# A change to a kernel

A Trainium2 kernel in raw Bass. Each change is traced through the code before it is run; then its result is given, and at the end why.

## The inputs

From the reference program:

~~~python
kernel_name = 'mk_prb_d1_jaxref_r8_7be27f'
_drawn_inputs = setup_inputs
def setup_inputs(seed: int=0):
    np.random.seed(seed)
    _w = jnp.asarray
    def _L0_attn_setup():
        import jax, jax.numpy as jnp
        import numpy as np
        N, L, D_IN, H, HD, D_OUT = (4, 256, 128, 16, 64, 128)
        DIM = H * HD
        key = jax.random.key(seed)
        ks = jax.random.split(key, 5)
        s_in = 1.0 / np.sqrt(D_IN)
        s_d = 1.0 / np.sqrt(DIM)
        return {'data': jax.random.normal(ks[0], (N, L, D_IN), jnp.float32), 'W_qkv': jax.random.uniform(ks[1], (D_IN, 3 * DIM), jnp.float32, -s_in, s_in), 'b_qkv': jax.random.uniform(ks[2], (3 * DIM,), jnp.float32, -s_in, s_in), 'W_out': jax.random.uniform(ks[3], (DIM, D_OUT), jnp.float32, -s_d, s_d), 'b_out': jax.random.uniform(ks[4], (D_OUT,), jnp.float32, -s_d, s_d)}
    _L0_attn_in = _L0_attn_setup()
    def _L0_ffn_setup():
        import jax, jax.numpy as jnp
        import numpy as np
        from jax import lax
        T, B, I, M, O = (32, 64, 128, 128, 128)
        def _xavier(key, shape):
            fan_out, fan_in = shape
            limit = float(np.sqrt(6.0 / (fan_in + fan_out)))
            return jax.random.uniform(key, shape, jnp.float32, -limit, limit)
        key = jax.random.key(seed)
        ks = jax.random.split(key, 9)
        x = jax.random.normal(ks[0], (T, B, I), jnp.float32)
        return {'x': x, 'wf': _xavier(ks[1], (M, I)), 'uf': _xavier(ks[2], (M, M)), 'bf': jnp.zeros((M,), jnp.float32), 'wi': _xavier(ks[3], (M, I)), 'ui': _xavier(ks[4], (M, M)), 'bi': jnp.zeros((M,), jnp.float32), 'wc': _xavier(ks[5], (M, I)), 'uc': _xavier(ks[6], (M, M)), 'bc': jnp.zeros((M,), jnp.float32), 'wo': _xavier(ks[7], (O, I)), 'uo': _xavier(ks[8], (O, M)), 'bo': jnp.zeros((O,), jnp.float32), 'in_c': jnp.zeros((M,), jnp.float32)}
    _L0_ffn_in = _L0_ffn_setup()
    _d = {'L0_attn_data': _L0_attn_in['data'], 'L0_attn_W_qkv': _L0_attn_in['W_qkv'], 'L0_attn_b_qkv': _L0_attn_in['b_qkv'], 'L0_attn_W_out': _L0_attn_in['W_out'], 'L0_attn_b_out': _L0_attn_in['b_out'], 'L0_ffn_wf': _L0_ffn_in['wf'], 'L0_ffn_uf': _L0_ffn_in['uf'], 'L0_ffn_bf': _L0_ffn_in['bf'], 'L0_ffn_wi': _L0_ffn_in['wi'], 'L0_ffn_ui': _L0_ffn_in['ui'], 'L0_ffn_bi': _L0_ffn_in['bi'], 'L0_ffn_wc': _L0_ffn_in['wc'], 'L0_ffn_uc': _L0_ffn_in['uc'], 'L0_ffn_bc': _L0_ffn_in['bc'], 'L0_ffn_wo': _L0_ffn_in['wo'], 'L0_ffn_uo': _L0_ffn_in['uo'], 'L0_ffn_bo': _L0_ffn_in['bo'], 'L0_ffn_in_c': _L0_ffn_in['in_c']}
    _x0 = _d['L0_attn_data']
    _d['L0_attn_data'] = jax.random.normal(jax.random.fold_in(jax.random.key(seed), 1), (8, 512, 128), dtype=_x0.dtype)
    del _x0
    return _d
def setup_inputs(seed=0):
    import zlib
    import numpy as np
    out = dict(_drawn_inputs(seed))
    spreads = {'L0_ffn_bf': (0.0, 0.736),
     'L0_ffn_bi': (0.0, 0.698),
     'L0_ffn_bc': (0.0, 0.1),
     'L0_ffn_bo': (0.0, 0.1),
     'L0_ffn_in_c': (0.0, 0.8)}
    factors = {'L0_attn_W_qkv': 3.775, 'L0_attn_b_out': 3.666}
    for name, (base, spread) in spreads.items():
        noise = np.random.default_rng([zlib.crc32(name.encode()), seed]).standard_normal(out[name].shape)
        drawn = base * np.exp(spread * noise) if base else spread * noise
        out[name] = jnp.asarray(drawn.astype(out[name].dtype))
    for name, factor in factors.items():
        out[name] = (out[name] * factor).astype(out[name].dtype)
    return out
~~~

## The kernel

This version passes the check below. Parts that the changes do not touch are left out, as marked.

~~~python
import concourse.bass as bass
from concourse import mybir
from contextlib import ExitStack
def build_block(nc, data, W_qkv, b_qkv, W_out, b_out, wf, uf, bf, wi, ui, bi, wc, uc, bc, wo, uo, bo, in_c, out):
    f32 = mybir.dt.float32
    f32r = mybir.dt.float32r
    ALU = mybir.AluOpType
    ACT = mybir.ActivationFunctionType
    AX = mybir.AxisListType
    P = 128
    N, L, D = data.shape
    DIM = W_qkv.shape[1] // 3
    PAIRS = DIM // P
    HD = P // 2
    TB = L // P
    SCALE = float(HD) ** -0.5
# ... lines 17 to 21 left out
    OWN = [slice(0, HD), slice(HD, P)]
    AUX = [slice(0, 1), slice(HD, HD + 1)]
    data_t = data.rearrange("n (b p) d -> p n b d", p=P)
# ... lines 25 to 29 left out
    with ctx:
        def sb(name, shape, dt=f32):
            return ctx.enter_context(nc.sbuf_tensor(name, shape, dt))
        def sem(name):
            return ctx.enter_context(nc.semaphore(name))
        ident = sb("ident", [P, P])
        ones = sb("ones", [P, HD])
        bcol = sb("bcol", [P, 32])
        bhalf = sb("bhalf", [P, 2])
        bfin = sb("bfin", [P, 1])
        probs = sb("probs", [P, 2, 2, TB, L])
        XH = sb("XH", [P, 2, L], f32r)
        XL = sb("XL", [P, 2, L], f32r)
        WH = sb("WH", [P, 3 * DIM], f32r)
        WL = sb("WL", [P, 3 * DIM], f32r)
# ... lines 45 to 47 left out
        VALL = sb("VALL", [P, TB, DIM])
# ... lines 49 to 54 left out
        MROW = sb("MROW", [P, 2, 2, L], f32r)
# ... lines 56 to 67 left out
        RES = sb("RES", [P, TB, D])
        XN = sb("XN", [P, 3, TB, D])
# ... lines 70 to 76 left out
        TT = sb("TT", [P, 2, 32])
        epst = sb("epst", [P, 1])
        spare = sb("spare", [P, 2])
        stats = sb("stats", [P, N, TB, 6])
        std = sb("std", [P, N, TB])
        mv = sb("mv", [P, N, TB, 2])
        rstd = sb("rstd", [P, N, TB])
# ... lines 84 to 86 left out
        def x_raw(n):
            if n < 3:
                return XN[:, n, :, :]
            return (blocks_of(OT[:, :]), blocks_of(TG[:, :]), RES[:, :, :], blocks_of(U[:, 2, :]),
                    blocks_of(U[:, 3, :]))[n - 3]
        x_store = nc.dram_tensor("x_store", [N, 2, P, L], f32, kind="Internal").ap()
        W_raw = probs[:, 0, :, :, :].rearrange("p a b l -> p (a b l)")[:, 0:3 * DIM]
# ... lines 94 to 99 left out
        st = ctx.enter_context(nc.psum_tensor("st", [P, 2, 2, L], f32))
        mx = ctx.enter_context(nc.psum_tensor("mx", [P, 2, L], f32))
        pv = ctx.enter_context(nc.psum_tensor("pv", [P, L], f32))
        misc = ctx.enter_context(nc.psum_tensor("misc", [P, L], f32))
        first_v = [pv[:, :], misc[:, :], pv[:, :], misc[:, :]]
        first_q = [st[:, 0, 0, :], st[:, 1, 0, :], pv[:, :], st[:, 0, 0, :]]
        first_k = [st[:, 0, 1, :], st[:, 1, 1, :], misc[:, :], st[:, 0, 1, :]]
        folded = st[:, 0, 0, 0:1]
        q_banks, k_banks = [st[:, 0, 0, :], st[:, 1, 0, :]], [st[:, 0, 1, :], st[:, 1, 1, :]]
        value_banks = [pv[:, :], misc[:, :]]
        GATES = (1, 0, 2)
        gate_banks = [misc[:, :], mx[:, 0, :], mx[:, 1, :]]
        def x_bank(n):
            return pv[:, :] if n else mx[:, 0, :]
        w_banks = [pv[:, :], misc[:, :]]
# ... lines 115 to 121 stand in the diff
                                                             sem("bias_fold"), sem("bias_fin"))
        gw_tr, gw_raw, gw_hi, gw_lo = sem("gw_tr"), sem("gw_raw"), sem("gw_hi"), sem("gw_lo")
# ... lines 124 to 130 stand in the diff
            sem("h_done"), sem("ht_done"))
        q_done, k_done, v_done, den_done, o_done, tr_done = (
            sem("q_done"), sem("k_done"), sem("v_done"), sem("den_done"), sem("o_done"), sem("tr_done"))
        st_done, mx_done, pv_done = sem("st_done"), sem("mx_done"), sem("pv_done")
        v_evac, q_hi, k_hi, exp_done, pv_evac, o_evac = (
            sem("v_evac"), sem("q_hi"), sem("k_hi"), sem("exp_done"),
            sem("pv_evac"), sem("o_evac"))
        q_lo, k_lo, red_done, tt_done, den_used, r16_done, rd_done, out_done = (
            sem("q_lo"), sem("k_lo"), sem("red_done"), sem("tt_done"), sem("den_used"), sem("r16_done"),
            sem("rd_done"), sem("out_done"))
        sum_part, sum_done, norm_done, last_norm = sem("sum_part"), sem("sum_done"), sem("norm_done"), sem("last_norm")
        d_m, d_r = [sem("d_m_even"), sem("d_m_odd")], sem("d_r")
        out_turned = sem("out_turned")
        wo_hi, wo_lo, ah_done, al_done = sem("wo_hi"), sem("wo_lo"), sem("ah_done"), sem("al_done")
        ld_again = [sem("ld_again6"), sem("ld_again7")]
        d_store, d_last, d_first = [sem("d_store_even"), sem("d_store_odd")], sem("d_last"), sem("d_first")
        early_in, early_turned, early_done, early_out = sem("early_in"), sem("early_turned"), sem("early_done"), sem("early_out")
        four_done, four_turned, four_inverted = sem("four_done"), sem("four_turned"), sem("four_inverted")
        d_xs, d_res, out_rows = sem("d_xs"), sem("d_res"), sem("out_rows")
        def wait(eng, s, value):
            if not (isinstance(value, int) and value <= 0):
                eng.wait_ge(s, value)
        def fours(n, j):
            return STRETCHES * n + j + 1
        def joined(s):
            return U[:, s % 4, :]
        def placed(n, s):
            return (STRETCHES * n + s // 2 + 1) * 64
        def cell_step(n, j):
            return STRETCHES * n + j if isinstance(n, int) and n < 2 else N
        def batches(eng, step):
            step(0, True, False)
            step(1, False, False)
# ... lines 164 to 183 stand in the diff
                sp.dma_start(x_store[n, 1, :, :], XL[:, n % 2, :].bitcast(f32)).then_inc(d_store[n % 2], 16)
            def load_x(n, hi, lo, landed):
                for i in range(2):
                    if not isinstance(n, int) or n % 2 == i:
                        sp.wait_ge(d_store[i], 32 * (n // 2 + 1) if isinstance(n, int) else 32 * (N // 2))
                sp.dma_start(hi.bitcast(f32), x_store[n, 0, :, :]).then_inc(landed, 16)
                sp.dma_start(lo.bitcast(f32), x_store[n, 1, :, :]).then_inc(landed, 16)
            def spread_divisors(n, j):
                sp.wait_ge(four_inverted, fours(n, j) - 1)
                sp.sem_inc(passed_sp, 1)
                for a in range(2):
                    for to, of, count in ((0, 0, 32), (32, 0, 64), (96, 32, 32)):
                        sp.dma_start(RX[to:to + count, a, :],
                                     R4[HD * a + of:HD * a + of + count, :]).then_inc(d_r, 16)
            def place_max(t, s):
# ... lines 199 to 215 stand in the diff
                        for i in range(2):
                            sp.wait_ge(xn_done, TB * (4 + i))
                            sp.dma_start(x_later[i], data_t[:, 6 + i, :, :]).then_inc(ld_again[i], 16)
                    if 0 < cell_step(n, j) < N:
                        store_x(cell_step(n, j))
                    if not (first and j == 0):
                        spread_divisors(n, j)
                    if j == 0 and cell_step(n, j) == N:
                        sp.wait_ge(state_done, N + 1)
                        if last:
                            load_x(0, XH[:, 1, :], XL[:, 1, :], d_first)
                        load_x(n - 1, XH[:, 0, :], XL[:, 0, :], d_last)
                    if cell_step(n, j) == 4:
                        sp.wait_ge(xn_done, TB * 6)
# ... lines 230 to 232 left out
                    if not (last and j == 3):
                        place_max(8 * n + 2 * j + 2, 2 * j + 2)
# ... lines 235 to 241 left out
                    if j == 1 and not last:
# ... lines 243 to 246 left out
                        load_x(n + 1, XSH[:, :], XSL[:, :], d_xs)
                    if not (last and j == 3):
                        place_max(8 * n + 2 * j + 3, 2 * j + 3)
# ... lines 250 to 258 left out
            sp.dma_start(RES[:, :, :], data_t[:, N - 1, :, :]).then_inc(d_res, 16)
# ... lines 260 to 262 left out
            sp.wait_ge(early_out, 64)
        @block.gpsimd
        def _(pool):
            nc.gpsimd.memset(ident[:, :], 0.0).then_inc(id0, 1)
            pool.wait_ge(id0, 1)
            nc.gpsimd.affine_select(out=ident[:, :], in_=ident[:, :], compare_op=ALU.not_equal, fill=1.0, base=0,
                                    pattern=[[-1, P]], channel_multiplier=1).then_inc(id1, 1)
            nc.gpsimd.memset(ones[:, :], 1.0).then_inc(ones_set, 1)
            pool.wait_ge(ones_set, 1)
            nc.gpsimd.memset(MROW[:, :, :].bitcast(f32), 0.0).then_inc(pads_set, 1)
            nc.gpsimd.memset(ONEROW[:, :].bitcast(f32), 0.0).then_inc(pads_set, 1)
            pool.wait_ge(pads_set, 2)
            nc.gpsimd.memset(NM[:, :, :], 0.0).then_inc(pads_nm, 1)
            for h in range(2):
# ... lines 277 to 285 stand in the diff
                if n >= 6:
                    pool.wait_ge(ld_again[n - 6], 16)
                source = x_raw(n) if n < 6 else x_later[n - 6]
                for b in range(TB):
                    nc.gpsimd.tensor_scalar(XN[:, n % 3, b, :], source[:, b, :], mv[:, n, b, 0:1], rstd[:, n, b:b + 1],
                                            ALU.subtract, ALU.mult).then_inc(xn_done, 1)
            def lo_gates(k):
                pool.wait_ge(gw_raw, k + 1)
                pool.wait_ge(gw_hi, k + 1)
                nc.gpsimd.tensor_tensor(gwL[:, 4 * k:4 * k + 4, :], gw_half[k], gwH[:, 4 * k:4 * k + 4, :],
# ... lines 296 to 301 stand in the diff
            def normalise(t, s):
                pool.wait_ge(rd_done, t + 1)
                pool.wait_ge(pv_evac, t + 1)
                nc.gpsimd.tensor_tensor(joined(s), joined(s), RD[:, s % 2, :], ALU.mult).then_inc(norm_done, 1)
            def lo_out(t, s):
                pool.wait_ge(ah_done, t + 1)
                nc.gpsimd.tensor_tensor(AL[:, s % PAIRS, :], joined(s), AH[:, s % PAIRS, :],
                                        ALU.subtract).then_inc(al_done, 1)
            def first_sum(n, j, t, s):
                pool.wait_ge(exp_done, 4 * t + 2)
                wait(pool, four_done, fours(n, j) - 1)
                e = probs[:, s % 2, :, :, :]
                nc.gpsimd.tensor_tensor(PSUMK[:, s % 2, :, :], e[:, :, 0, :], e[:, :, 1, :], ALU.add).then_inc(sum_part, 1)
            def second_sum(t, s):
# ... lines 316 to 324 left out
            def step(n, first, last):
                for j in range(STRETCHES):
# ... lines 327 to 341 left out
                    if first and j == 0:
                        pool.wait_ge(wo_hi, 1)
                        nc.gpsimd.tensor_tensor(WOL[:, :, :], WO[:, :, :], WOH[:, :, :], ALU.subtract).then_inc(wo_lo, 1)
            batches(pool, step)
        @block.scalar
        def _(act):
            act.dma_start(brow[0:3 * PAIRS, :], b_qkv.rearrange("(c r) -> c r", r=P)).then_inc(ld_b, 16)
            for i, v in enumerate((b_out, bf, bi, bc, bo, in_c)):
                act.dma_start(brow[B_OUT + i:B_OUT + i + 1, :], v.rearrange("(a r) -> a r", a=1)).then_inc(ld_b, 16)
            act.wait_ge(eps_set, 1)
            nc.scalar.activation(spare[:, 0:1], epst[:, :], ACT.Sqrt)
            def deviation(n0, n1):
                act.wait_ge(bn_done, TB * n1)
                nc.scalar.activation(std[:, n0:n1, :], mv[:, n0:n1, :, 1], ACT.Sqrt, bias=epst[:, :]).then_inc(std_done, 1)
            def hi_x(n):
                act.wait_ge(xt_done, n + 1)
                if n >= 2:
                    act.wait_ge(d_store[n % 2], 32 * (n // 2))
# ... lines 360 to 367 stand in the diff
                if g == 2:
                    act.wait_ge(state_done, r + 1)
                nc.scalar.activation(tg[:, :] if g == 2 else gate_banks[k], gate_banks[k], ACT.Tanh,
                                     bias=bcol[:, B_C:B_C + 1] if g == 2 else bhalf[:, g:g + 1],
                                     scale=1.0 if g == 2 else 0.5).then_inc(t_done, 1)
            def hi_state(r):
                act.wait_ge(state_done, r + 1)
                nc.scalar.copy(DH[:, :], state[:, :]).then_inc(state_hi, 1)
            def tanh_h(count, out=OT):
                act.wait_ge(h_done, count)
                nc.scalar.activation(out[:, :], misc[:, :], ACT.Tanh, bias=bcol[:, B_O:B_O + 1]).then_inc(ht_done, 1)
            def hi_q(t, s, source):
                act.wait_ge(q_done, t + 1)
                wait(act, st_done, 4 * t - 12)
                nc.scalar.activation(QH[:, s % 4, :], source, ACT.Identity,
                                     bias=bcol[:, s % PAIRS:s % PAIRS + 1]).then_inc(q_hi, 1)
            def hi_k(t, s, source):
                act.wait_ge(k_done, t + 1)
                wait(act, st_done, 4 * t - 12)
                nc.scalar.activation(KH[:, s % 4, :], source, ACT.Identity,
                                     bias=bcol[:, PAIRS + s % PAIRS:PAIRS + s % PAIRS + 1]).then_inc(k_hi, 1)
            def evac_v(projected, half, tb, source):
                act.wait_ge(v_done, projected)
                nc.scalar.copy(VALL[:, tb, half * L:(half + 1) * L], source).then_inc(v_evac, 1)
            def evac_pv(t, s):
                act.wait_ge(pv_done, t + 1)
                wait(act, al_done, t - 3)
                if isinstance(t, int) and t == 2:
                    act.wait_ge(bn_done, TB * N)
                nc.scalar.copy(joined(s), value_banks[s % 2]).then_inc(pv_evac, 1)
            def hi_out(n, t, s):
# ... lines 399 to 401 left out
                nc.scalar.copy(AH[:, s % PAIRS, :], joined(s)).then_inc(ah_done, 1)
# ... lines 403 to 405 left out
                    wait(act, pv_done, t - 1)
                    wait(act, sum_done, t - 1)
                nc.scalar.activation(probs[:, s % 2, :, u, :], st[:, u % 2, :, :], ACT.Exp,
                                     scale=SCALE).then_inc(exp_done, 1)
            def hi_gates(k):
                act.wait_ge(gw_tr, k + 1)
                nc.scalar.mul(gw_half[k], w_banks[k].rearrange("p (w m) -> p w m", m=P),
                              0.5 if k else 1.0).then_inc(gw_raw, 1)
                nc.scalar.mul(gwH[:, 4 * k:4 * k + 4, :], w_banks[k].rearrange("p (w m) -> p w m", m=P),
                              0.5 if k else 1.0).then_inc(gw_hi, 1)
            deviation(0, 1)
            hi_weights(0)
            hi_x(0)
# ... lines 419 to 437 stand in the diff
                    evac_v(6 + t, 1 if j < 2 else 0, 2 * (j % 2) + k, value_banks[k])
            def step(n, first, last):
                for j in range(STRETCHES):
                    s, t, r = 2 * j, 8 * n + 2 * j, cell_step(n, j)
                    ahead = not (last and j >= 2)
                    if not (first and j == 0):
                        evac_pv(t - 1, s - 1)
                    if not (first and j < 2):
                        hi_out(n, t - 3, s - 3)
                    if first and j == 0:
                        hi_q(2, 2, first_q[2])
                    exps(t, s, 0)
                    if first and j == 0:
                        hi_k(2, 2, first_k[2])
                    for u in range(1, TB):
                        exps(t, s, u)
                    if first and j == 0:
                        hi_q(3, 3, first_q[3])
                        hi_k(3, 3, first_k[3])
                        evac_values(t, j)
                        act.wait_ge(gw_lo, 2)
                    for u in range(TB):
                        exps(t + 1, s + 1, u)
                    if ahead:
                        if not (first and j == 0):
                            evac_values(t, j)
                        for k in range(2):
                            hi_q(t + 4 + k, s + 4 + k, q_banks[k])
                            hi_k(t + 4 + k, s + 4 + k, k_banks[k])
# ... lines 467 to 476 left out
                    if last and j == 2:
                        act.wait_ge(out_turned, N - 1)
                        tanh_h(N)
                    evac_pv(t, s)
                    if first and j == 0:
                        act.wait_ge(ld_wo, 16)
                        nc.scalar.copy(WOH[:, :, :], WO[:, :, :]).then_inc(wo_hi, 1)
                    elif not (last and j == 3):
                        hi_out(n, t - 2, s - 2)
                    if first and j == 1:
                        deviation(3, N)
            batches(act, step)
        @block.vector
# ... lines 490 to 496 stand in the diff
                for b in range(TB):
                    dve.wait_ge(bn_part, TB * n + b + 1)
                    nc.vector.bn_aggr(mv[:, n, b, :], stats[:, n, b, :]).then_inc(bn_done, 1)
            def moments(n):
                spread(n)
                aggregate(n)
            def half_moments(n, half):
                spread(n, (2 * half, 2 * half + 1))
                if half:
                    aggregate(n)
            def invert(k, n0, n1):
                dve.wait_ge(std_done, k + 1)
                nc.vector.reciprocal(rstd[:, n0:n1, :], std[:, n0:n1, :]).then_inc(rstd_done, 1)
            def standardise(n):
                dve.wait_ge(rstd_done, 1)
                for b in range(TB):
# ... lines 513 to 521 stand in the diff
            def lo_state(r):
                dve.wait_ge(state_hi, r + 1)
                nc.vector.tensor_tensor(DL[:, :], state[:, :], DH[:, :], ALU.subtract).then_inc(state_lo, 1)
            def forget(r):
                dve.wait_ge(t_done, 3 * r + 2)
                dve.wait_ge(state_done, r + 1)
                nc.vector.scalar_tensor_tensor(mx[:, 0, :], mx[:, 0, :], 1.0, state[:, :], ALU.add, ALU.mult).then_inc(ab_done, 1)
            def admit(r):
                dve.wait_ge(t_done, 3 * r + 3)
                nc.vector.scalar_tensor_tensor(tg[:, :], misc[:, :], 1.0, tg[:, :], ALU.add, ALU.mult).then_inc(ab_done, 1)
            def update(r):
                dve.wait_ge(ab_done, 2 * r + 2)
                nc.vector.scalar_tensor_tensor(state[:, :], mx[:, 0, :], 0.5, tg[:, :], ALU.mult, ALU.add).then_inc(state_done, 1)
            def lo_k(t, s, source):
                dve.wait_ge(k_hi, t + 1)
                nc.vector.scalar_tensor_tensor(KL[:, s % 4, :], source,
                                               bcol[:, PAIRS + s % PAIRS:PAIRS + s % PAIRS + 1],
                                               KH[:, s % 4, :], ALU.add, ALU.subtract).then_inc(k_lo, 1)
            def lo_q(t, s, source):
                dve.wait_ge(q_hi, t + 1)
                nc.vector.scalar_tensor_tensor(QL[:, s % 4, :], source, bcol[:, s % PAIRS:s % PAIRS + 1],
                                               QH[:, s % 4, :], ALU.add, ALU.subtract).then_inc(q_lo, 1)
            def maxima(t, s, b):
                if b == 0:
                    wait(dve, tt_done, t - 1)
                dve.wait_ge(mx_done, 4 * t + b + 1)
                nc.vector.tensor_reduce(NM[:, s % 2, 0:2 * TB].rearrange("p (h b) -> p h b", h=2)[:, :, b],
                                        mx[:, :, :], AX.X, ALU.max, negate=True).then_inc(red_done, 1)
            def turn_max(n, t, s):
                dve.wait_ge(red_done, 4 * t + 4)
                wait(dve, d_m[s % 2], placed(n, s) - 64)
                nc.vector.transpose(TT[:, s % 2, :], NM[:, s % 2, :]).then_inc(tt_done, 1)
            def divisors(t, s, source, count):
                r = RD[:, s % 2, :]
                dve.wait_ge(den_done, count)
                wait(dve, norm_done, t - 1)
                nc.vector.transpose(r, source).then_inc(den_used, 1)
                dve.wait_ge(den_used, count)
                nc.vector.reciprocal(R16[:, :], r.rearrange("p (c j) -> p c j", j=32)[:, :, 0]).then_inc(r16_done, 1)
                dve.wait_ge(r16_done, count)
# ... lines 562 to 577 left out
            def join(n, last=False):
                dve.wait_ge(o_done, n + 1)
                if isinstance(n, int) and n == 0:
                    dve.wait_ge(xn_done, TB * 7)
                    nc.vector.tensor_scalar(OT[:, :], mx[:, 1, :], bfin[:, :], None, ALU.add).then_inc(o_evac, 1)
                else:
                    dve.wait_ge(ht_done, n + 1 if isinstance(n, int) else n)
                    nc.vector.scalar_tensor_tensor(OT[:, :], (mx[:, 0, :] if last else mx[:, 1, :]), bfin[:, :], OT[:, :], ALU.add,
                                                   ALU.add).then_inc(o_evac, 1)
            def turn_out(n):
                dve.wait_ge(o_evac, n + 1)
                if isinstance(n, int) and n == 0:
                    dve.wait_ge(xn_done, TB * N)
                nc.vector.transpose(turned, OT[:, :]).then_inc(out_turned, 1)
            def finish(n):
                dve.wait_ge(out_turned, n + 1)
                dve.wait_ge(d_res, 64 * n + 64)
                nc.vector.tensor_tensor(resid, turned.rearrange("p (j c) -> p j c", c=32), resid, ALU.add).then_inc(out_done, 1)
            def add_early():
                dve.wait_ge(ht_done, N - 2)
                nc.vector.transpose(turned, tg[:, :]).then_inc(early_turned, 1)
                dve.wait_ge(early_turned, 1)
                dve.wait_ge(early_in, 64)
                nc.vector.tensor_tensor(early, turned.rearrange("p (j c) -> p j c", c=32), early, ALU.add).then_inc(early_done, 1)
# ... lines 602 to 614 stand in the diff
            lo_q(0, 0, first_q[0])
            maxima(0, 0, 1)
            lo_k(0, 0, first_k[0])
            maxima(0, 0, 2)
            invert(1, 1, 3)
            lo_q(1, 1, first_q[1])
            maxima(0, 0, 3)
            turn_max(0, 0, 0)
            lo_k(1, 1, first_k[1])
            maxima(1, 1, 0)
            dve.wait_ge(bias_fold, 1)
            nc.vector.tensor_tensor(bfin[:, :], folded, bcol[:, B_OUT:B_OUT + 1], ALU.add).then_inc(bias_fin, 1)
            maxima(1, 1, 1)
            lo_state(0)
            maxima(1, 1, 2)
            lo_q(2, 2, first_q[2])
            maxima(1, 1, 3)
            turn_max(0, 1, 1)
            lo_k(2, 2, first_k[2])
            def step(n, first, last):
                for j in range(STRETCHES):
# ... lines 636 to 640 left out
                    if first and j == 0:
                        maxima(2, 2, 0)
                        lo_q(3, 3, first_q[3])
                        lo_k(3, 3, first_k[3])
                        maxima(2, 2, 1)
                        moments(3)
# ... lines 647 to 649 left out
                    elif coming:
                        for b in range(TB):
# ... lines 652 to 655 left out
                    if coming:
                        for b in range(TB):
# ... lines 658 to 686 left out
                    if last and j == 3:
                        for k in range(2):
                            normalise(t - 2 + k, s - 2 + k)
                        divisors(t, s, mx[:, 1, :], 1)
# ... lines 691 to 705 left out
        def _(pe):
# ... lines 707 to 711 left out
            def turn_x(n):
                pe.wait_ge(xn_done, TB * n + TB)
                for b in range(TB):
                    last = nc.tensor.transpose(x_bank(n)[:, b * P:(b + 1) * P], XN[:, n % 3, b, :], ident[:, :])
# ... lines 716 to 725 left out
            def project(n, s, column, done, dst):
                nn = n + s // PAIRS
                c = slice(column + (s % PAIRS) * P, column + (s % PAIRS) * P + P)
                product(dst[:, :], [(WH[:, c], XH[:, nn % 2, :]), (WL[:, c], XH[:, nn % 2, :]),
                                     (WH[:, c], XL[:, nn % 2, :])]).then_inc(done, 1)
# ... lines 731 to 742 left out
            def project_pair(s, k, t, slots):
                groups = []
                for column, dst in ((0, q_banks[k]), (DIM, k_banks[k])):
                    c = slice(column + (s % PAIRS) * P, column + (s % PAIRS) * P + P)
                    groups.append((dst, [(WH[:, c], XSH), (WL[:, c], XSH), (WH[:, c], XSL)]))
# ... lines 748 to 752 left out
            def project_values(t, j, slots, staged):
                half, tb = 1 if j < 2 else 0, 2 * (j % 2)
                c = slice(2 * DIM + half * L, 2 * DIM + (half + 1) * L)
                groups = []
                for k in range(2):
                    b = slice((tb + k) * P, (tb + k + 1) * P)
                    groups.append((value_banks[k], [(XSH[:, b], WH[:, c]), (XSL[:, b], WH[:, c]), (XSH[:, b], WL[:, c])]))
                if 0 in slots:
                    wait(pe, pv_evac, t)
                    if j == 2:
                        pe.wait_ge(d_xs, staged)
# ... lines 764 to 766 left out
            def project_v(half, tb, hi=XSH, lo=XSL, dst=misc):
                c = slice(2 * DIM + half * L, 2 * DIM + (half + 1) * L)
                b = slice(tb * P, (tb + 1) * P)
                product(dst[:, :], [(hi[:, b], WH[:, c]), (lo[:, b], WH[:, c]),
                                    (hi[:, b], WL[:, c])]).then_inc(v_done, 1)
            def score_maxima(t, s, b):
                if b == 0:
                    pe.wait_ge(q_hi, t + 1)
                    pe.wait_ge(k_hi, t + 1)
                wait(pe, red_done, 4 * t + b)
                for h in range(2):
                    last = nc.tensor.matmul(mx[:, h, :], QH[OWN[h], s % 4, b * P:(b + 1) * P], KH[OWN[h], s % 4, :],
                                            start=True, stop=True)
                last.then_inc(mx_done, 1)
            def scores(n, t, s, u, parts=range(4)):
                b = slice(u * P, (u + 1) * P)
# ... lines 783 to 785 left out
                for i in parts:
# ... lines 787 to 791 left out
                    else:
                        if u == 0:
                            pe.wait_ge(d_m[s % 2], placed(n, s))
                        for h in range(2):
                            last = nc.tensor.matmul(st[:, u % 2, h, :], ONEROW[OWN[h], :], MROW[OWN[h], s // 2 % 2, s % 2, :],
                                                    start=False, stop=True)
                        last.then_inc(st_done, 1)
            def values(n, t, s, blocks=range(TB)):
                for kb in blocks:
                    for h in range(2):
                        last = nc.tensor.matmul(value_banks[s % 2][OWN[h], :],
                                                VALL[:, kb, s * P + h * HD:s * P + (h + 1) * HD],
                                                probs[:, s % 2, h, kb, :], start=(kb == 0), stop=(kb == TB - 1))
                    if kb == TB - 1:
# ... lines 806 to 831 left out
                    last.then_inc(o_done, 1)
            def turn_out(n):
                pe.wait_ge(o_evac, n + 1)
                for b in range(TB):
                    last = nc.tensor.transpose(misc[:, b * P:(b + 1) * P], OT[:, b * P:(b + 1) * P], ident[:, :])
                last.then_inc(tr_done, 1)
            def turn_gates(k):
                pe.wait_ge(ld_w, 16 * 8)
                for i in range(4):
                    last = nc.tensor.transpose(w_banks[k][:, i * P:(i + 1) * P], w_raw[:, 4 * k + i, :], ident[:, :])
                last.then_inc(gw_tr, 1)
            def fold(pairs):
                for c in pairs:
                    last = nc.tensor.matmul(folded, WO[:, c, :], bcol[:, B_V + c:B_V + c + 1], start=(c == 0),
# ... lines 846 to 854 stand in the diff
            pe.wait_ge(wl_done[1], 1)
            project(0, 0, DIM, k_done, first_k[0])
# ... lines 857 to 882 stand in the diff
                    if k == 1:
                        pe.wait_ge(red_done, evacuated)
                    recurrence(GATES[k], XH[:, r % 2, :], XL[:, r % 2, :], gate_done, r, gate_banks[k])
            def step(n, first, last):
                for j in range(STRETCHES):
                    s, t, r = 2 * j, 8 * n + 2 * j, cell_step(n, j)
                    ahead = not (last and j >= 2)
                    coming = not (last and j == 3)
                    if first and j == 0:
                        score_maxima(1, 1, 0)
                        fold((5, 6, 7))
                        pe.wait_ge(q_lo, 2)
                        pe.wait_ge(k_lo, 2)
                        scores(0, 0, 0, 1, (0, 1, 2))
                        score_maxima(1, 1, 1)
                        pe.wait_ge(bias_fin, 1)
# ... lines 899 to 910 stand in the diff
                        scores(0, 0, 0, 3)
                        score_maxima(2, 2, 0)
                        pe.wait_ge(exp_done, 3)
                        project(0, 3, 0, q_done, first_q[3])
# ... lines 915 to 920 stand in the diff
                        pe.wait_ge(q_lo, 4)
                        pe.wait_ge(k_lo, 4)
                        scores(0, 1, 1, 0)
                        score_maxima(2, 2, 2)
                        scores(0, 1, 1, 1)
                        score_maxima(2, 2, 3)
                        scores(0, 1, 1, 2)
                        scores(0, 1, 1, 3, (0, 1))
                        score_maxima(3, 3, 0)
                        scores(0, 1, 1, 3, (2, 3))
                    elif coming:
                        if not first and j == 2:
                            pe.wait_ge(o_evac, n)
                        pe.wait_ge(state_done, r + 1)
                        score_maxima(t + 2, s + 2, 0)
# ... lines 936 to 941 left out
                    else:
# ... lines 943 to 945 left out
                        if coming:
                            score_maxima(t + 2, s + 2, 1)
# ... lines 948 to 951 left out
                        if coming:
                            score_maxima(t + 2, s + 2, 2)
# ... lines 954 to 957 left out
                        if coming:
                            score_maxima(t + 2, s + 2, 3)
# ... lines 960 to 963 left out
                        if coming:
                            score_maxima(t + 3, s + 3, 0)
# ... lines 966 to 969 left out
                        if coming:
                            score_maxima(t + 3, s + 3, 1)
                    if first and j == 0:
                        project_pair(s + 4, 0, t, (0, 1, 2))
                        score_maxima(t + 3, s + 3, 1)
                        project_pair(s + 5, 1, t, (0, 1, 2))
                        project_pair(s + 4, 0, t, (3, 4, 5))
                        score_maxima(t + 3, s + 3, 2)
                        project_pair(s + 5, 1, t, (3, 4, 5))
                        score_maxima(t + 3, s + 3, 3)
                    elif ahead:
# ... lines 981 to 983 left out
                        score_maxima(t + 3, s + 3, 2)
# ... lines 985 to 987 left out
                        score_maxima(t + 3, s + 3, 3)
# ... lines 989 to 995 left out
                    if j == 1 and not first:
# ... lines 997 to 1003 left out
                        project_out(mx[:, 1, :])
# ... lines 1005 to 1016 left out
                    if last and j == 3:
                        pe.wait_ge(pv_evac, t)
                        pe.wait_ge(al_done, 8 * N - 4)
                        project_out(mx[:, 0, :], range(PAIRS - 4))
                        pe.wait_ge(norm_done, 8 * N - 2)
                        project_whole(mx[:, 0, :], range(PAIRS - 4, PAIRS - 2))
# ... lines 1023 to 1031 left out
                    if coming and not ahead:
                        score_maxima(t + 3, s + 3, 2)
                    values(n, t, s, (2, 3))
                    if coming and not ahead:
                        score_maxima(t + 3, s + 3, 3)
                    if not coming:
                        sums(t, s, mx[:, 1, :])
# ... lines 1039 to 1056 left out
            project_whole(mx[:, 0, :], (PAIRS - 2,))
            pe.wait_ge(last_norm, 1)
            project_whole(mx[:, 0, :], (PAIRS - 1,))
# ... lines 1060 to 1079 left out
~~~

## The check

Each version is built for the chip and then run in the instruction-level simulator with its race detector on. The run must end, and the outputs must be finite and agree with the reference within bounds. A version can fail by a data race, a semaphore race, a deadlock, NaN or inf, wrong values, a read of memory that it has not written, or a refusal by the build. The simulator fills memory that was never written with NaN and refuses most reads of bytes that still belong to an earlier tile. The race detector takes semaphore waits and drains, with what follows from them, as order. Queue order serves between TensorE's matmuls and transposes, except in the row-tile case below; on another engine it does not order a compute instruction's write after an earlier compute instruction's read, whatever the distance. It also counts as data races, when nothing orders them, two engines on one PSUM bank and 32-partition quadrant, reads included; two matmuls from different row tiles of one tiling mode into one bank and quadrant; and two Pool instructions in which different Q7 cores both read or both write the same 16 partitions, the cores being counted from each operand's start partition. A wait on an engine's compute instruction covers its earlier compute instructions. Most reads of SBUF or PSUM bytes last written under another tensor's name are refused, padding included.

## Change 1, to the kernel above

~~~diff
--- before.py
+++ after.py
@@ -115,7 +115,7 @@
         passed_sp = sem("passed_sp")
         ld_x0 = sem("ld_x0")
         ld_b, ld_w, ld_wo = sem("ld_b"), sem("ld_w"), sem("ld_wo")
-        ld_x = [sem("ld_x12"), sem("ld_x34"), sem("ld_x57")]
+        ld_x = [sem("ld_x1"), sem("ld_x2"), sem("ld_x34"), sem("ld_x57")]
         ld_W = [sem("ld_Wq"), sem("ld_Wk"), sem("ld_Wv")]
         id0, id1, ones_set, pads_set, pads_nm, eps_set = sem("id0"), sem("id1"), sem("ones_set"), sem("pads_set"), sem("pads_nm"), sem("eps_set")
         bias_tr, bias_col, bias_half, bias_fold, bias_fin = (sem("bias_tr"), sem("bias_col"), sem("bias_half"),
@@ -124,7 +124,7 @@
         bn_part, bn_done, std_done, rstd_done, xn_done, xt_done, xh_done, xl_done = (
             sem("bn_part"), sem("bn_done"), sem("std_done"), sem("rstd_done"), sem("xn_done"), sem("xt_done"),
             sem("xh_done"), sem("xl_done"))
-        wh_done, wl_done = sem("wh_done"), [sem("wl_q"), sem("wl_k"), sem("wl_v")]
+        wh_done, wl_done = sem("wh_done"), [sem("wl_q"), sem("wl_k"), sem("wl_v"), sem("wl_q_rest"), sem("wl_k_rest")]
         v_half, p_half = sem("v_half"), sem("p_half")
         state_done, state_hi, state_lo, gate_done, t_done, ab_done, h_done, ht_done = (
             sem("state_done"), sem("state_hi"), sem("state_lo"), sem("gate_done"), sem("t_done"), sem("ab_done"),
@@ -164,20 +164,22 @@
             with eng.Fori(2, N - 1) as n:
                 step(n, False, False)
             step(N - 1, False, True)
+        PARTS = [slice(0, 2 * P), slice(DIM, DIM + 2 * P), slice(2 * DIM, 3 * DIM), slice(2 * P, DIM),
+                 slice(DIM + 2 * P, 2 * DIM)]
+        ROUNDED = (1, 2, 3, 4, 5)
         STANDARDISED = {(0, 0): 2, (2, 0): 3, (2, 1): 4, (3, 0): 5, (3, 1): 6, (4, 0): 7}
         block = ctx.enter_context(nc.Block())
         @block.sync
         def _(sp):
             sp.dma_start(XN[:, 0, :, :], data_t[:, 0, :, :]).then_inc(ld_x0, 16)
-            for i in range(2):
-                sp.dma_start(W_raw[:, i * DIM:(i + 1) * DIM], W_qkv[:, i * DIM:(i + 1) * DIM]).then_inc(ld_W[i], 16)
-            sp.dma_start(XN[:, 1:3, :, :], data_t[:, 1:3, :, :]).then_inc(ld_x[0], 16)
+            sp.dma_start(W_raw[:, 0:DIM], W_qkv[:, 0:DIM]).then_inc(ld_W[0], 16)
+            sp.dma_start(XN[:, 1, :, :], data_t[:, 1, :, :]).then_inc(ld_x[0], 16)
+            sp.dma_start(W_raw[:, DIM:2 * DIM], W_qkv[:, DIM:2 * DIM]).then_inc(ld_W[1], 16)
+            sp.dma_start(XN[:, 2, :, :], data_t[:, 2, :, :]).then_inc(ld_x[1], 16)
             sp.dma_start(W_raw[:, 2 * DIM:3 * DIM], W_qkv[:, 2 * DIM:3 * DIM]).then_inc(ld_W[2], 16)
             for i, w in enumerate((wf, wi, wc, wo, uf, ui, uc, uo)):
                 sp.dma_start(w_raw[:, i, :], w).then_inc(ld_w, 16)
             sp.dma_start(WO[:, :, :], Wo_v).then_inc(ld_wo, 16)
-            for n in range(3, N):
-                sp.dma_start(x_raw(n), data_t[:, n, :, :]).then_inc(ld_x[1 if n < 5 else 2], 16)
             def store_x(n):
                 sp.wait_ge(xl_done, n + 1)
                 sp.dma_start(x_store[n, 0, :, :], XH[:, n % 2, :].bitcast(f32)).then_inc(d_store[n % 2], 16)
@@ -199,17 +201,22 @@
                 sp.wait_ge(tt_done, t + 1)
                 wait(sp, st_done, 4 * t - 8 - 4 * (s % 2))
                 sp.sem_inc(passed_sp, 1)
+                for g in range(4):
+                    place_block(s, g)
+            def place_block(s, g):
                 to = MROW[0:HD + 1:HD, s // 2 % 2, s % 2, :].bitcast(f32).rearrange("p (b g i) -> p b g i", b=TB, g=4)
-                for g in range(4):
-                    of = 32 * g
-                    sp.dma_start(to[:, :, g, :], TT[of:of + 2 * TB, s % 2, :]).then_inc(d_m[s % 2], 16)
+                sp.dma_start(to[:, :, g, :], TT[32 * g:32 * g + 2 * TB, s % 2, :]).then_inc(d_m[s % 2], 16)
             sp.wait_ge(xl_done, 1)
             sp.dma_start(XSH[:, :].bitcast(f32), XH[:, 0, :].bitcast(f32)).then_inc(d_xs, 16)
             sp.dma_start(XSL[:, :].bitcast(f32), XL[:, 0, :].bitcast(f32)).then_inc(d_xs, 16)
+            sp.wait_ge(pads_set, 4)
+            sp.wait_ge(tt_done, 1)
+            for g in range(2):
+                place_block(0, g)
+            place_max(1, 1)
+            for n in range(3, N):
+                sp.dma_start(x_raw(n), data_t[:, n, :, :]).then_inc(ld_x[2 if n < 5 else 3], 16)
             store_x(0)
-            sp.wait_ge(pads_set, 4)
-            place_max(0, 0)
-            place_max(1, 1)
             def step(n, first, last):
                 for j in range(STRETCHES):
                     if cell_step(n, j) == 3:
@@ -277,9 +284,9 @@
                 nc.gpsimd.memset(ONEROW[AUX[h], :].bitcast(f32), 1.0).then_inc(pads_set, 1)
                 pool.wait_ge(pads_set, 3 + h)
             def lo_weights(i):
-                pool.wait_ge(wh_done, i + 1)
-                nc.gpsimd.tensor_tensor(WL[:, i * DIM:(i + 1) * DIM], W_raw[:, i * DIM:(i + 1) * DIM],
-                                        WH[:, i * DIM:(i + 1) * DIM], ALU.subtract).then_inc(wl_done[i], 1)
+                pool.wait_ge(wh_done, ROUNDED[i])
+                nc.gpsimd.tensor_tensor(WL[:, PARTS[i]], W_raw[:, PARTS[i]], WH[:, PARTS[i]],
+                                        ALU.subtract).then_inc(wl_done[i], 1)
             def standardise(n):
                 pool.wait_ge(rstd_done, 2 if n < 3 else 3)
                 wait(pool, xt_done, n - 2)
@@ -296,6 +303,8 @@
                                         ALU.subtract).then_inc(gw_lo, 1)
             lo_weights(0)
             lo_weights(2)
+            lo_weights(3)
+            lo_weights(4)
             standardise(1)
             for k in range(2):
                 lo_gates(k)
@@ -360,8 +369,8 @@
                     act.wait_ge(state_done, n)
                 nc.scalar.copy(XH[:, n % 2, :], x_bank(n)).then_inc(xh_done, 1)
             def hi_weights(i):
-                act.wait_ge(ld_W[i], 16)
-                nc.scalar.copy(WH[:, i * DIM:(i + 1) * DIM], W_raw[:, i * DIM:(i + 1) * DIM]).then_inc(wh_done, 1)
+                act.wait_ge(ld_W[i % 3], 16)
+                nc.scalar.copy(WH[:, PARTS[i]], W_raw[:, PARTS[i]]).then_inc(wh_done, 1)
             def tanh_gate(r, k):
                 g = GATES[k]
                 act.wait_ge(gate_done, 3 * r + k + 1)
@@ -419,19 +428,27 @@
             act.wait_ge(bias_tr, 1)
             nc.scalar.copy(bcol[:, 0:BIASES], misc[:, 0:BIASES]).then_inc(bias_col, 1)
             hi_weights(1)
+            hi_q(0, 0, first_q[0])
+            hi_k(0, 0, first_k[0])
             hi_weights(2)
+            hi_q(1, 1, first_q[1])
+            hi_k(1, 1, first_k[1])
             hi_state(0)
-            for s in range(2):
-                hi_q(s, s, first_q[s])
-                hi_k(s, s, first_k[s])
             deviation(1, 3)
+            hi_weights(3)
+            hi_weights(4)
             for tb in range(TB):
                 evac_v(tb + 1, 0, tb, first_v[tb])
+            act.wait_ge(pads_set, 4)
+            act.wait_ge(tt_done, 1)
+            for g in range(2, 4):
+                to = MROW[0:HD + 1:HD, 0, 0, :].bitcast(f32).rearrange("p (b g i) -> p b g i", b=TB, g=4)
+                act.dma_start(to[:, :, g, :], TT[32 * g:32 * g + 2 * TB, 0, :]).then_inc(d_m[0], 16)
             for k in range(2):
                 hi_gates(k)
             nc.scalar.activation(spare[:, 1:2], epst[:, :], ACT.Exp)
             act.wait_ge(bias_half, 1)
-            for i in range(3):
+            for i in range(5):
                 act.wait_ge(wl_done[i], 1)
             def evac_values(t, j):
                 for k in range(2):
@@ -490,7 +507,7 @@
         def _(dve):
             nc.vector.memset(epst[:, :], EPS).then_inc(eps_set, 1)
             def spread(n, blocks=range(TB)):
-                dve.wait_ge(ld_x[(n - 1) // 2 if n < 5 else 2] if n else ld_x0, 16 if n < 3 else 32 if n < 5 else 48)
+                dve.wait_ge(ld_x[n - 1 if n < 3 else 2 if n < 5 else 3] if n else ld_x0, 16 if n < 3 else 32 if n < 5 else 48)
                 for b in blocks:
                     nc.vector.bn_stats(stats[:, n, b, :], x_raw(n)[:, b, :]).then_inc(bn_part, 1)
             def aggregate(n):
@@ -513,9 +530,9 @@
                     nc.vector.tensor_scalar(XN[:, n % 3, b, :], x_raw(n)[:, b, :], mv[:, n, b, 0:1], rstd[:, n, b:b + 1],
                                             ALU.subtract, ALU.mult).then_inc(xn_done, 1)
             def lo_weights(i):
-                dve.wait_ge(wh_done, i + 1)
-                nc.vector.tensor_tensor(WL[:, i * DIM:(i + 1) * DIM], W_raw[:, i * DIM:(i + 1) * DIM],
-                                        WH[:, i * DIM:(i + 1) * DIM], ALU.subtract).then_inc(wl_done[i], 1)
+                dve.wait_ge(wh_done, ROUNDED[i])
+                nc.vector.tensor_tensor(WL[:, PARTS[i]], W_raw[:, PARTS[i]], WH[:, PARTS[i]],
+                                        ALU.subtract).then_inc(wl_done[i], 1)
             def lo_x(n):
                 dve.wait_ge(xh_done, n + 1)
                 nc.vector.tensor_tensor(XL[:, n % 2, :], x_bank(n), XH[:, n % 2, :], ALU.subtract).then_inc(xl_done, 1)
@@ -602,13 +619,13 @@
             moments(0)
             invert(0, 0, 1)
             standardise(0)
+            moments(1)
             lo_x(0)
             lo_weights(1)
             dve.wait_ge(bias_col, 1)
             nc.vector.tensor_scalar(bhalf[:, :], bcol[:, B_F:B_F + 2], 0.5, None, ALU.mult).then_inc(bias_half, 1)
             nc.vector.tensor_scalar(state[:, :], bcol[:, IN_C:IN_C + 1].to_broadcast([P, L]), 2.0, None,
                                     ALU.mult).then_inc(state_done, 1)
-            moments(1)
             moments(2)
             dve.wait_ge(pads_nm, 1)
             maxima(0, 0, 0)
@@ -846,9 +863,14 @@
                                             stop=(c == PAIRS - 1))
                 if c == PAIRS - 1:
                     last.then_inc(bias_fold, 1)
+            def keep_busy(count):
+                for i in range(count):
+                    nc.tensor.matmul(mx[:, 1, 0:P], ident[:, :], ident[:, :], start=True, stop=True)
+            keep_busy(11)
             turn_x(0)
             pe.wait_ge(ld_b, 16 * 7)
             nc.tensor.transpose(misc[:, 0:BIASES], brow[0:BIASES, :], ident[0:BIASES, 0:BIASES]).then_inc(bias_tr, 1)
+            keep_busy(5)
             pe.wait_ge(xl_done, 1)
             pe.wait_ge(wl_done[0], 1)
             project(0, 0, 0, q_done, first_q[0])
@@ -857,26 +879,25 @@
             project(0, 1, 0, q_done, first_q[1])
             score_maxima(0, 0, 0)
             project(0, 1, DIM, k_done, first_k[1])
+            score_maxima(0, 0, 1)
             pe.wait_ge(wl_done[2], 1)
             pe.wait_ge(bias_col, 1)
             project_v(0, 0, XH[:, 0, :], XL[:, 0, :], first_v[0])
-            score_maxima(0, 0, 1)
+            score_maxima(0, 0, 2)
             project_v(0, 1, XH[:, 0, :], XL[:, 0, :], first_v[1])
             pe.wait_ge(ld_wo, 16)
             pe.wait_ge(q_lo, 1)
             fold((0, 1))
-            score_maxima(0, 0, 2)
+            score_maxima(0, 0, 3)
             for tb in range(2, TB):
                 pe.wait_ge(v_evac, tb - 1)
                 project_v(0, tb, XH[:, 0, :], XL[:, 0, :], first_v[tb])
-            score_maxima(0, 0, 3)
             for k in range(2):
                 pe.wait_ge(v_evac, 3 + k)
                 turn_gates(k)
             fold((2, 3, 4))
             pe.wait_ge(ones_set, 1)
             pe.wait_ge(pads_set, 4)
-            pe.wait_ge(d_xs, 32)
             def gates(r, evacuated, which=range(3)):
                 pe.wait_ge(xl_done, r + 1)
                 for k in which:
@@ -899,12 +920,14 @@
                         scores(0, 0, 0, 0, (0, 1, 2))
                         pe.wait_ge(gw_raw, 1)
                         pe.wait_ge(gw_hi, 1)
+                        pe.wait_ge(wl_done[3], 1)
                         project(0, 2, 0, q_done, first_q[2])
                         score_maxima(1, 1, 2)
                         scores(0, 0, 0, 0, (3,))
                         scores(0, 0, 0, 1, (3,))
                         pe.wait_ge(gw_raw, 2)
                         pe.wait_ge(gw_hi, 2)
+                        pe.wait_ge(wl_done[4], 1)
                         project(0, 2, DIM, k_done, first_k[2])
                         score_maxima(1, 1, 3)
                         scores(0, 0, 0, 2)
@@ -915,6 +938,7 @@
                         project(0, 3, DIM, k_done, first_k[3])
                         pe.wait_ge(q_lo, 3)
                         pe.wait_ge(k_lo, 3)
+                        pe.wait_ge(d_xs, 32)
                         project_values(0, 0, (0, 1, 2), 64)
                         score_maxima(2, 2, 1)
                         project_values(0, 0, (3, 4, 5), 0)
~~~

### Trace

1. Hunks in order.
   - `ld_x` becomes four semaphores, and `wl_done` five.
   - `PARTS`/`ROUNDED` cut WH, WL and W_raw into five column ranges.
   - SP loads x1 and x2 separately. The loads of x3 to x7 move behind `place_max(1, 1)`, and `store_x(0)` behind those. `place_max(0, 0)` becomes two `place_block` calls.
   - Pool's and ACT's weight halves follow `PARTS`, with parts 3 and 4 added. ACT interleaves `hi_q`/`hi_k` with the weights, issues two MROW DMAs on `d_m[0]`, and waits on five `wl_done`.
   - DVE's `spread` index changes, `lo_weights` follows `PARTS`, and `moments(1)` moves up.
   - PE gains `keep_busy` on `mx[:, 1, 0:P]`, shifts the first maxima by one place, waits on `wl_done[3]` and `wl_done[4]`, and moves its `d_xs` wait later.

2. Semaphore indices of the x loads. For n=1, `n - 1` gives `ld_x[0]` at 16; for n=2, `ld_x[1]` at 16. n=3 and 4 use `ld_x[2]` at 32, and SP sends exactly two there. n=5 to 7 use `ld_x[3]` at 48, and three are sent. Every wait needs the full sum of its semaphore, so no partial count can pass it.

3. Column cover, with P=128 and DIM=1024. `PARTS` are 0:256, 1024:1280, 2048:3072, 256:1024 and 1280:2048, which are disjoint and cover 3072. ACT rounds 0, 1, 2, 3, 4, so `wh_done` values 1 to 5 match `ROUNDED`. Parts 3 and 4 wait on `ld_W[0]` and `ld_W[1]` through `i % 3`, the DMAs that carry those columns.

4. Does PE read a late part early? `project(0, 0, ...)` and `project(0, 1, ...)` use columns 0:256 and 1024:1280, behind `wl_done[0]` and `wl_done[1]`. Values use part 2, behind `wl_done[2]`. `project(0, 2, 0, ...)` reads 256:384 after `pe.wait_ge(wl_done[3], 1)`, and `project(0, 2, DIM, ...)` reads 1280:1408 after `wl_done[4]`. Heads 3 and up come later in the queue. Each `wl_done` follows its `wh_done`, so WH is covered too.

5. W_raw lies in `probs[:, 0]`. Can Exp overwrite it before parts 3 and 4 are subtracted? ACT waits on all five `wl_done` before the first `exps`. That also covers ACT's own earlier reads through `wh_done`.

6. `keep_busy(11)` reads `ident`, which Pool writes. The old first reader, `turn_x(0)`, waits only on `xn_done`, whose producer DVE has no printed link to `id1`. The printed text between `turn_x` and its call has no `id1` wait either. The passing code therefore needs it in the unprinted lines at the start of the PE block, ahead of both readers. Those lines decide it and are left out; nothing printed points against it.

7. `keep_busy` target. L=512 fp32 fills 2 KiB, so `mx[:, 1, :]` is another bank than `x_bank(0)`, which is `mx[:, 0, :]`. ACT's `hi_x(0)` and DVE's `lo_x(0)` read only the latter. The next writer of `mx[:, 1]` is `score_maxima(0, 0, 0)`, with row-tiled operands. It waits on `q_hi` 1, which follows `q_done` from a later PE instruction, and a wait on an engine's compute instruction covers its earlier compute instructions. `start=True` clears that bank's bits; the Trainium skill's PSUM page confines the clearing to the one 2 KiB bank. No collision here.

8. Deadlock at startup? PE: q0, k0, q1, then `score_maxima(0, 0, 0)` needs `q_hi` 1 and `k_hi` 1. ACT gives them after `hi_weights(1)`, before `hi_weights(2)`. PE then projects k1, and maximum 1 needs `red_done` 1. DVE reaches `maxima(0, 0, 0)` after `moments(1)` and `moments(2)`, which need only x1 and x2. `wl_done[2]` needs `wh_done` 3, which ACT gives after `hi_k(0)`. ACT's `hi_q(1)` and `hi_k(1)` need `q_done` 2 and `k_done` 2, both already issued. `deviation(1, 3)` needs `bn_done` 12, which DVE has by then, so `invert(1, 1, 3)` runs. Maximum 3 needs `red_done` 3, reached after `lo_k(0)` and `maxima(0, 0, 2)`. No circle.

9. Next: `evac_v` on ACT follows parts 3 and 4, which need only loads. PE's value blocks 2 and 3 need `v_evac` 1 and 2, given in that order. ACT's wait on `tt_done` 1 needs `turn_max(0, 0, 0)`, whose maxima PE issues before those blocks. ACT then issues its DMAs before `hi_gates`, so they do not depend on later gate work.

10. `d_m[0]`: SP moves g=0, 1 and ACT g=2, 3, for 64 in all. `placed(0, 0)` is 64, so PE's wait needs all four. Could `place_max(2, 2)` fill the count early? It waits on `tt_done` 3, and DVE's `turn_max` for t=2 waits on `placed(0, 2) - 64` = 64 first. The four destinations are disjoint 32-column blocks of MROW partitions 0 and 64; both issuers wait on `pads_set` 4 after Pool's memsets. TT slot 0 is rewritten only after that same 64.

11. The split call omits one `sp.sem_inc(passed_sp, 1)`. Would a waiter be one short? No printed line waits on `passed_sp`; the left-out lines could, but nothing printed shows one.

12. x3 to x7 now follow `tt_done` 2. Does anything before `turn_max(0, 1, 1)` need them? PE's head-1 maxima and scores need `gw_raw`, `gw_hi`, `d_m[0]` and parts 3 and 4, all free of x3. DVE reads x3 first in `moments(3)`, after that turn. The later `place_max(2, 2)` comes behind the loads in SP's queue. So SP cannot starve DVE.

13. Do the late loads overwrite live data? Their targets are OT, TG, RES and U slots 2 and 3. The earliest printed U2 writer is `evac_pv` at t=2, behind `bn_done` 32, hence after all the x landed. U3 comes after it on ACT. OT, TG and RES wait for later phases.

14. `d_xs`: PE waits for 32 directly before `project_values(0, 0, ...)`, the first printed read of XSH and XSL; the earlier projections use `XH[:, 0]`. SP's next load into XSH is at j=1, behind `place_max(3, 3)` and so `tt_done` 4. Maximum (3, 3, 3) is issued on PE after the `d_xs` wait, so the new increments cannot meet the old wait.

15. `store_x(0)` later: `hi_x(2)` still waits on `d_store[0]` 32 before rewriting XH slot 0, and `load_x` waits on the store counts.

16. Banks again: `first_v[1]` is misc, and PE waits on `bias_col` before writing it. `fold((0, 1))` writes bank `st[:, 0, 0]` after `q_lo` 1, so both readers of `first_q[0]` have finished. ACT's reads for head 1 are in `st[:, 1, ...]`, other banks. DVE's reductions are fenced by `red_done`.

17. Weighing. The printed lines close each new order. The riskiest new access is the MROW fill from two queues, closed by `placed(0, 0)` = 64 and DVE's wait for that count. The residue is the unprinted `id1` wait and any unprinted reader of `passed_sp`. The forecast is a pass.

Verdict before the run: it passes the check (chance of passing: 82 in 100).

### Result

The version failed with a data race.

~~~text
RaceCondition: Single-core race (core 0)
READ(bcol) without proper synchronization with prior op WRITE(bcol) which is Activation instruction #12, but this READ is only synchronized with Activation instructions through #11.
Prior Instruction I-1298 : ACT TensorCopy wait:S[bias_tr]>=1 out=[dt.float32@bcol_set:[[32, 128], [1, 30]]] in=[dt.float32@misc_set:[[512, 128], [1, 30]]]  update:S[bias_col]++1
Current Instruction I-1302 : ACT Activation wait:S[q_done]>=1 out=[dt.float32r@QH_set:[[2048, 128], [1, 512]]] in=[dt.float32@st_set:[[2048, 128], [1, 512]], dt.float32@bcol_set:[[32, 128], [1, 1]], 1, 0] func=ActivationFunctionType.Identity  update:S[q_hi]++1
~~~

## Trying a fix

The message says that ACT's Identity activation, behind `q_done` >= 1, reads `bcol` while ordered only through Activation instruction #11; the prior write, #12, is ACT's copy from `misc` that raises `bias_col`. The reader is `hi_q(0, 0, first_q[0])`. Before the change, `hi_state(0)` stood ahead of it: its wait on `state_done` 1 follows DVE's wait on `bias_col`, so the copy was covered. Moving `hi_q(0, 0, first_q[0])` ahead of `hi_state(0)` set the fault off: `q_done` 1 carries no `bias_col`, since PE waits on that only later. A repair must give ACT the copy's completion before its first bias read. One wait there also covers `hi_k(0)`, `hi_q(1)` and `hi_k(1)`, and keeps the interleaving. DVE and PE already wait on `bias_col` themselves.

~~~diff
--- before.py
+++ after.py
@@ -429,4 +429,5 @@
             nc.scalar.copy(bcol[:, 0:BIASES], misc[:, 0:BIASES]).then_inc(bias_col, 1)
             hi_weights(1)
+            act.wait_ge(bias_col, 1)
             hi_q(0, 0, first_q[0])
             hi_k(0, 0, first_k[0])
~~~

The wait counts the only printed increment of `bias_col`, raised by ACT's own earlier copy, so it orders the bias reads and cannot close a circle: that copy needs only `bias_tr` from PE. No memory or new count is added. The remaining risk is a second fault hidden by the first, most of all in the split `MROW` fill, in `keep_busy` reading `ident`, or in left-out lines using `passed_sp`. Printed orders for the rest hold, so a pass is likely. Chance of passing: 83 in 100.

The patched version passed the check.

The run confirms that the one wait ends the reported race and that no second fault was behind it; the patched version was not run on a chip. The patch cures the fault and keeps the whole change. It gives up only ACT's freedom to start `hi_q(0, 0, first_q[0])` before its own copy has finished. `hi_k(0)`, `hi_q(1)` and `hi_k(1)` were already ordered, through PE's `pe.wait_ge(wl_done[1], 1)`. No other printed place needs mending.

## Why change 1 failed

The check decides it: outside TensorE, program order does not stand in for a semaphore or drain between a write and a later access.

Harm on a chip is unclear. The Trainium skill's VectorE page measures a stale ScalarE accumulator output as the next op's `scale`; here `hi_weights(1)` stands between, a remedy measured only for DVE.

The trace in hindsight. Step 8 went wrong by omission. It followed "ACT gives them after `hi_weights(1)`, before `hi_weights(2)`" as a deadlock question only, and never asked who orders the bias operand of the moved `hi_q`. Step 16 followed the banks that `hi_q` reads, and no step visited `bcol` as an input of ACT.

The printed code was enough. Tracing `q_done` 1 backwards reaches no later ACT work than that behind `xl_done` 1 and `wl_done[0]`, because PE's wait on `wl_done[1]` comes after the first query projection.

Step 17's claim that the printed lines close each new order is therefore false. The risk that it ranked highest, the MROW fill from two queues, raised no fault in the patched version, and neither did the `id1` wait or `passed_sp`.

To carry over. When an instruction on an engine other than TensorE is moved ahead of a semaphore wait, trace every operand, a bias included, back through the waits left before it: a producer earlier on the same engine still needs a wait or a drain between, direct or implied.
